# A change to a kernel

A Trainium2 kernel in raw Bass. Each change is traced through the code before it is run; then its result is given, and at the end why.

## The inputs

From the reference program:

~~~python
kernel_name = 'mk_flamingo_gated_d1_seqx_r8_ee8ec2'
~~~

The reference program's inputs, by name, type and shape:

~~~text
x: float32 [32, 128, 128]
ctx_1024: float32 [32, 128, 128]
g_xattn: float32 [1]
g_ffn: float32 [1]
L0_xattn_Wqkv: float32 [128, 384]
L0_xattn_bqkv: float32 [384]
L0_xattn_Wqkv_aux: float32 [128, 384]
L0_xattn_bqkv_aux: float32 [384]
L0_xattn_Wo: float32 [128, 128]
L0_xattn_bo: float32 [128]
L0_xattn_g: float32 [16]
L0_ffn_gate_w: float32 [64, 128]
L0_ffn_gate_bias: float32 [64]
L0_ffn_We_gate: float32 [64, 128, 64]
L0_ffn_We_up: float32 [64, 128, 64]
L0_ffn_We_down: float32 [64, 64, 128]
L0_ffn_Ws_gate: float32 [128, 64]
L0_ffn_Ws_up: float32 [128, 64]
L0_ffn_Ws_down: float32 [64, 128]
~~~

## The kernel

This version passes the check below. Parts that the changes do not touch are left out, as marked.

~~~python
from contextlib import ExitStack
import concourse.bass as bass
from concourse import mybir
F32 = mybir.dt.float32
F32R = mybir.dt.float32r
BF16 = mybir.dt.bfloat16
FP16 = mybir.dt.float16
ALU = mybir.AluOpType
ACT = mybir.ActivationFunctionType
AXX = mybir.AxisListType.X
P = 128
H, DH = 16, 8
PART = 3
Q_AT = (1, 2, 0)
K_AT = (0, 1, 2)
ROWS_S = 6 * DH
SHIFT = 60
# ... lines 18 to 28 stand in the diff
ROUNDS = UNITS // 2
E, F = 64, 64
NG, TG, TK = 8, 4, 8
ROUTE_SCALE = 2.5
LOW, MARK, LOWER, HIGH = -3.0e38, -3.2e38, -3.4e38, 3.0e38
class Map:
    def __init__(self, nc, base, end):
        self.nc, self.at, self.end = nc, base, end
    def __call__(self, name, shape, dt):
        size = {F32: 4, F32R: 4, BF16: 2, FP16: 2}[dt]
        for n in shape[1:]:
            size *= n
        t = self.nc.alloc_sbuf_tensor_at(name, shape, dt, offset=self.at)
        self.at += (size + 31) // 32 * 32
        assert self.at <= self.end, (name, self.at, self.end)
        return t
def wait(eng, sem, value):
    if isinstance(value, int) and value <= 0:
        return
    eng.wait_ge(sem, value)
def wait_tick(nc, sem, value, tick):
    wait(nc.vector, sem, value)
    if not isinstance(value, int):
        nc.vector.tensor_copy(tick[0:1, 1:2], tick[0:1, 0:1])
def build(nc, x, ctx, g_xattn, g_ffn, Wqkv, bqkv, Wqkv_aux, bqkv_aux, Wo, bo, g_head,
          gate_w, gate_bias, We_gate, We_up, We_down, Ws_gate, Ws_up, Ws_down, out):
    NB = x.shape[0]
    CH = 2
    TC = CH * P
    base = (nc.sbuf_base + 63) // 64 * 64
    end = nc.sbuf_usable_end
# ... lines 60 to 65 left out
    with ExitStack() as ctx_:
# ... lines 67 to 102 left out
        cw_base = keep.at
# ... lines 104 to 127 left out
def attention(nc, sem, m, m_cw, psum, v):
# ... lines 129 to 136 left out
    NB, CH, TC = v["NB"], v["CH"], v["TC"]
    gw_in, gbias, xld, g_in, xl_in = v["gw_in"], v["gbias"], v["xld"], v["g_in"], v["xl_in"]
    NC = NB // CH
    BODY = 2 * CH
    LOOPS = NB // BODY
    NST = 3
    NX = 6
    HALF = P // 2
    HH = H // 2
    x2 = [m(f"x2_{i}", [P, CH, P], F32) for i in range(2)]
    late = NC - 3
    stack_q, stack_k = [], []
    for i in range(NST):
        base = m.at
        stack_q.append(m(f"stack_q{i}", [P, HH, CH, P], BF16))
        stack_k.append(m(f"stack_k{i}", [P, HH, CH, 2, P], BF16))
        if i == late % NST:
            m_late = Map(nc, base, m.at)
        if i == (late + 1) % NST:
            hhi_at = base
        if i == (late + 2) % NST:
            hlo_at = base
    kones = m("kones", [P, 4], BF16)
    x_at = m.at
    xin = [m(f"xin{i}", [P, CH, P], F32) for i in range(NX)]
    cin_at = m.at
# ... lines 163 to 171 left out
    xcT_at = m.at
    xcT = [m(f"xcT{i}", [P, 2, TC], F32) for i in range(2)]
# ... lines 174 to 177 left out
    rest = m("rest", [P, TC], F32)
    mid_at = m.at
    V = [m(f"V{i}", [P, 2, CH, H, VW], F32) for i in range(2)]
    prob = [m(f"prob{i}", [P, 2, HPU * P], F32) for i in range(RP)]
    mx = [m(f"mx{i}", [P, 4, HH], F32) for i in range(2)]
    nmax = m("nmax", [P, 8, 2, HH], BF16)
# ... lines 184 to 224 left out
    s_bank, st_bank, o_bank, misc = psum[0:2], psum[2:4], psum[4:6], psum[6:8]
    GR = K * NG
    f_sig_p = s_bank[0][:, 0:K * E]
    f_sc_p = s_bank[0][:, K * E:K * E + 4 * GR].rearrange("p (g e) -> p g e", e=4)
    def spare(first, n):
        return s_bank[1][:, first * GR:(first + n) * GR].rearrange("p (g e) -> p g e", e=n)
    f_top_p, f_low_p, f_mid_b = spare(0, 2), spare(2, 2), spare(4, 2)
    f_tb_p, f_lb_p, f_top_c, f_mid_c, f_pen_p = (spare(6 + n, 1) for n in range(5))
    f_wsum_p = s_bank[1][:, 11 * GR:11 * GR + K]
# ... lines 234 to 247 left out
    qk_ev, ka_ev, v_ev = sem("qk_copied"), sem("ka_copied"), sem("v_ready")
# ... lines 249 to 252 left out
    stk0 = [[sem(f"first_stack_half{a}_loaded{c}") for c in range(CH)] for a in range(2)]
    stk = [[sem(f"stack_half{a}_loaded{i}") for i in range(NST)] for a in range(2)]
    s_mm, mx_ok = sem("scores_for_max"), sem("max_taken")
    nm_neg, nm_hi, nm_ok, nm_mm, nm_ev = (sem(n) for n in (
        "max_negated", "nmax_hi", "nmax_ready", "nmax_transposed", "nmaxT_ready"))
    neg = misc[1][:, P:P + 4 * HH].rearrange("p (e h) -> p e h", h=HH)
    shift, shift_zero = sem("shift_rows_loaded"), sem("shift_rows_cleared")
    stack_clear = sem("stacks_cleared")
    st_mm, p_ok, pv_ok = sem("shifted_scores"), sem("p_ready"), sem("pv_done")
    o_ev, ot_mm, rd_ok, at_ok = sem("o_copied"), sem("o_transposed"), sem("rden_ready"), sem("att_ready")
    at_mm, at_ev, wo_mm = sem("att_transposed"), sem("attT_ready"), sem("wo_done")
    xb_ok, x2_ok = sem("xres_biased"), sem("x2_ready")
    x2_st = v["x2_st"]
    cv_hi, cv_lo = sem("weights_hi_ready"), sem("weights_lo_ready")
    fc_ok, fg_mm, fg_ev = sem("first_consts"), sem("gate_w_transposed"), sem("gate_wT_ready")
    fst_ok, fmv_ok, fvar_ok, frs_ok, fxn_ok = (sem(f"first_{n}") for n in ("stats", "mv", "var", "rstd", "xn"))
    fxt_mm, fhi_ok, fxT_ok, flo_ok = (sem(f"first_{n}") for n in ("x2_transposed", "xhi", "xT", "xlo"))
    flg_mm, fe_ok, fs_ok, frt, frd_ok, frw_ok, fwt_mm = (sem(f"first_{n}") for n in (
        "logits", "exponentials", "sigmoids", "route_step", "route_denominators", "route_weights", "weights_turned"))
    warm_ok = sem("silu_table_warm")
    fwt_ev, fwt_st = sem("first_wT_ready"), sem("first_wT_stored")
    x_v = x.rearrange("(n k) t d -> n t k d", k=CH)
    c_v = ctx.rearrange("(n k) t d -> n t k d", k=CH)
    x2_v = x2d.rearrange("(n k) t d -> n t k d", k=CH)
    q_v = q_d.rearrange("n s (d h) c t -> n (s d) (h c t)", d=DH)
    q0_v = q0_d.rearrange("c s (d h) t -> c (s d) (h t)", d=DH)
    k0_v = k0_d.rearrange("c s (d h) a t -> c (s d) (h a t)", d=DH)
    k_v = k_d.rearrange("n s (d h) c a t -> n (s d) (h c a t)", d=DH)
    SPLITS = 1 + CH
    EACH_E = 10
    FIRST_E = E // LOOPS
    LAST_E = E - FIRST_E - EACH_E * (LOOPS - 3)
    wts_v = wts_d.rearrange("c (p two) t -> c two p t", two=2)
    x2_four = x2d.rearrange("(c k) t d -> c t k d", k=K)
    SPLIT_FROM, LIGHT = 2, NC - 3
    SPLIT_AT = ([(n, c, 0) for n in range(SPLIT_FROM, LIGHT) for c in range(CH)]
# ... lines 289 to 295 stand in the diff
    def pair_lo(q):
        return w_lo[:, :, q, :]
    def pair_hi(q):
        return w_hi[:, q, :, :]
    one = lambda a: a.rearrange("(a n) -> a n", a=1)
    col = lambda a: a.rearrange("(n a) -> n a", a=1)
    def q_of(n):
        own = stack_q[n % NST][:]
        return own if n else own.rearrange("p h c t -> p (h c t)").rearrange("p (c h t) -> p h c t", c=CH, h=HH)
    def k_of(n):
        own = stack_k[n % NST][:]
        return own if n else own.rearrange("p h c a t -> p (h c a t)").rearrange("p (c h a t) -> p h c a t", c=CH, h=HH, a=2)
    def weight_loads(sp):
        sp.dma_start(wqkv[:], v["Wqkv"].rearrange("d (o n) -> d o n", o=3)).then_inc(w_qkv_in, 16)
        sp.dma_start(wqkva[:], v["Wqkv_aux"].rearrange("d (o n) -> d o n", o=3)).then_inc(w_qkv_in, 16)
    def bias_loads(sp):
        turned = lambda a: a.rearrange("(h d a) -> d h a", d=DH, a=1)
        for i, b in enumerate((turned(v["bqkv"][0:P]), turned(v["bqkv"][P:2 * P]), turned(v["bqkv_aux"][P:2 * P]))):
            sp.dma_start(bcol[:, i:i + 1], b, allow_slow_non_contiguous=True).then_inc(c_in, 16)
    def gate_side(eng, a):
        eng.dma_start(gc[:, a:a + 1], v["g_head"].rearrange("(h a b) -> h a b", a=1, b=1).to_broadcast([H, DH, 1])
                      ).then_inc(gate_in, 16)
        bias = (v["bqkv"], v["bqkv_aux"])[a][2 * P:3 * P]
        eng.dma_start(bv[:, a:a + 1], col(bias), allow_slow_non_contiguous=True).then_inc(gate_in, 16)
        eng.dma_start(wo[:, a, :], v["Wo"]).then_inc(wo_in, 16)
    def on_sp(sp):
        def load_x(n):
            wait(sp, x2_ok, CH * (n - NX + 1))
            sp.dma_start(xin[n % NX][:], x_v[n]).then_inc(x_in[n % NX], 16)
            wait(sp, t_ev, n - 1)
# ... lines 326 to 339 left out
        def load_stack_q(n):
            s = n % NST
            wait(sp, st_mm, UNITS * CH * (n - NST + 1))
            wait(sp, q_st[n % 2], 32 * ((n + 1) // 2))
            for half in (1, 0):
                sp.dma_start(stack_q[s][PARTS_AT[half]:PARTS_AT[half] + ROWS_S].rearrange("p h c t -> p (h c t)"),
                             pairs(q_v[n], DH, half, HH * TC)).then_inc(stk[half][s], 16)
        def load_stack_k(n):
            s = n % NST
            wait(sp, st_mm, UNITS * CH * (n - NST + 1))
            wait(sp, k_st[n % 2], 32 * ((n + 1) // 2))
            for half in (1, 0):
                sp.dma_start(stack_k[s][PARTS_AT[half]:PARTS_AT[half] + ROWS_S].rearrange("p h c a t -> p (h c a t)"),
                             pairs(k_v[n], 2 * DH, half, 2 * HH * TC)).then_inc(stk[half][s], 16)
# ... lines 354 to 366 left out
        def load_first(c):
            wait(sp, q_first, 64)
            for half in (1, 0):
                sp.dma_start(q_of(0)[PARTS_AT[half]:PARTS_AT[half] + ROWS_S, :, c].rearrange("p h t -> p (h t)"),
                             pairs(q0_v[c], DH, half, HH * P)).then_inc(stk0[half][c], 16)
            wait(sp, k_first[c], 32)
            for half in (1, 0):
                sp.dma_start(k_of(0)[PARTS_AT[half]:PARTS_AT[half] + ROWS_S, :, c].rearrange("p h a t -> p (h a t)"),
                             pairs(k0_v[c], 2 * DH, half, 2 * HH * P)).then_inc(stk0[half][c], 16)
# ... lines 376 to 420 left out
        def body(g, last):
            for j in range(2):
# ... lines 423 to 425 left out
                if n + 4 < NC:
                    load_x(n + 4)
                if not last:
                    if n == 0:
                        sp.wait_ge(stack_clear, NST)
# ... lines 431 to 434 left out
                elif not last and j == 0:
                    expert_weights(g, 0)
                    expert_weights(g, 1)
                if not last:
# ... lines 439 to 441 left out
                if n + 3 < NC:
# ... lines 443 to 458 left out
        sp.wait_ge(lo_ok, SPLITS * NC)
        for i in range(2):
            sp.wait_ge(q_st[i], 32 * (NC // 2 - 1 + i))
            sp.wait_ge(k_st[i], 32 * (NC // 2 - 1 + i))
# ... lines 463 to 467 left out
        store_x2(NC - 1, 1)
    def on_pool(pool):
# ... lines 470 to 493 left out
        def split(n, half, c):
            e, i = SPLITS * n + half * (c + 1), n % 2
            at = slice(0, TC) if half == 0 else slice(c * TC, (c + 1) * TC)
            src = (full_q[:].rearrange("p c t -> p (c t)"), full_k[:].rearrange("p c a t -> p (c a t)"))[half][:, at]
            hi, mid, low = ((parts_q, parts_k)[half][i][:, (Q_AT, K_AT)[half][s], at] for s in range(PART))
            unit = ones[:, 0:1].to_broadcast([P, TC])
            wait(pool, (qk_ev, ka_ev)[half], n + 1)
            if n == 2 and half == 0:
                wait(pool, q_first, 64)
            elif n == 2:
# ... lines 504 to 514 left out
        def splits(n):
            if 2 < n < NC - 1:
# ... lines 517 to 522 left out
        def clear_shift(b):
            n, c = b // CH, b % CH
            wait(pool, st_mm, UNITS * (b + 1))
            none = zero[64:68, 0:1].unsqueeze(1).to_broadcast([4, HH, P // 2])
            pool.tensor_tensor(q_of(n)[64:68, :, c, :].bitcast(F32), none, none,
# ... lines 528 to 534 left out
        def clear_v(i):
            pool.memset(V[i][:], 0.0).then_inc(v_zero, 1)
            pool.wait_ge(v_zero, 3 * i + 1)
            pool.memset(V[i][:, 0, :, :, DH], 1.0).then_inc(v_zero, 1)
            pool.memset(V[i][:, 1, :, :, 2 * DH + 1], 1.0).then_inc(v_zero, 1)
# ... lines 540 to 577 left out
        def weights_done(n):
            return sum(at[0] <= n for at in SPLIT_AT)
        def body(g, left):
            for j in range(2):
                n, b = 2 * g + j, BODY * g + CH * j
                if 0 < n and b - 1 + CH * NST < NB:
# ... lines 584 to 588 left out
                if n == NC - 2:
                    pool.wait_ge(st_mm, UNITS * b)
# ... lines 591 to 597 left out
                if b + CH * NST < NB:
# ... lines 599 to 601 left out
                if n + 3 < NC:
# ... lines 603 to 607 left out
    def on_act(act):
# ... lines 609 to 618 left out
        def clear_stack_q(i):
            return act.activation(stack_q[i][:].rearrange("p h c t -> p (h c t)").bitcast(F32),
                                  zero[:, 0:1].to_broadcast([P, HH * TC // 2]), ACT.Copy)
        def clear_last_stack():
            act.wait_ge(kones_rows, 1)
            clear_stack_q(NST - 1)
            for a in range(2):
                one_col = kones[:, 2 * a:2 * a + 2].bitcast(F32).unsqueeze(1).unsqueeze(1).to_broadcast([P, HH, CH, P // 2])
                ins = act.activation(stack_k[NST - 1][:, :, :, a, :].bitcast(F32), one_col, ACT.Copy)
# ... lines 628 to 636 left out
        def copy_qk(n):
            wait(act, qk_mm, n + 1)
            wait(act, lo_ok, SPLITS * n)
            for o, t in ((0, full_q[:]), (1, full_k[:, :, 0, :])):
                ins = act.activation(t, misc[0][:, o * TC:(o + 1) * TC].rearrange("p (c t) -> p c t", c=CH),
                                     ACT.Identity, bias=bcol[:, o:o + 1])
            ins.then_inc(qk_ev, 1)
        def copy_first_ka(n):
            wait(act, ka_mm, n + 1)
            act.activation(full_k[:, :, 1, :], misc[0][:, 0:TC].rearrange("p (c t) -> p c t", c=CH),
                           ACT.Identity, bias=bcol[:, 2:3]).then_inc(ka_ev, 1)
        def copy_v(n, i):
            wait(act, v_mm, n + 1)
            for a in range(2):
                c0 = a * (DH + 1)
                ins = act.activation(V[i][:, a, :, :, c0:c0 + DH],
                                     misc[0][:, a * TC:(a + 1) * TC].rearrange("p (c h d) -> p c h d", h=H, d=DH),
                                     ACT.Copy)
            ins.then_inc(v_ev, 1)
        def shift_rows(b):
            wait(act, nm_ev, b + 1)
            act.dma_start(q_of(b // CH)[SHIFT:SHIFT + 8, :, b % CH, :], nmaxT[:]).then_inc(shift, 16)
        def exps(b, r):
            pair = ROUNDS * b + r
            wait(act, st_mm, 2 * (pair + 1))
            wait(act, pv_ok, 2 * (pair + 1 - RP))
            act.activation(prob[pair % RP][:].rearrange("p u k -> p (u k)"), wide[:], ACT.Exp,
                           scale=scale).then_inc(p_ok, 1)
# ... lines 665 to 671 left out
        def copy_o(b, par):
            wait(act, pv_ok, UNITS * (b + 1))
            wait(act, ot_mm, b)
            act.activation(osb[:].rearrange("p u q -> p (u q)"), o_bank[par][:], ACT.Copy).then_inc(o_ev, 1)
        def copy_att(b, par):
            wait(act, at_mm, b + 1)
            wait(act, wo_mm, b)
            act.activation(attT[:].rearrange("p a q -> p (a q)"), o_bank[par][:, 0:2 * P], ACT.Copy).then_inc(at_ev, 1)
        def high_of(q):
            act.activation(pair_hi(q), pair_raw(q), ACT.Copy).then_inc(cv_hi, 1)
        def first_gate():
            act.wait_ge(fg_mm, 1)
            act.activation(gwT[:], misc[0][:, 0:E], ACT.Copy).then_inc(fg_ev, 1)
# ... lines 685 to 695 left out
        def first_exp():
            act.wait_ge(flg_mm, 1)
            act.activation(f_sig[:].rearrange("p k e -> p (k e)"), misc[0][:, 0:K * E], ACT.Exp,
                           scale=-1.0).then_inc(fe_ok, 1)
# ... lines 700 to 714 left out
        copy_v(0, 0)
        evac_t(2, 0)
        clear_last_stack()
        copy_qk(2)
        shift_rows(0)
        def body(g, left):
            last, before_last = left == 0, left == 1
            for k in range(BODY):
                b, n, i, odd = BODY * g + k, 2 * g + k // CH, k // CH, k % CH
                first = b == 0
                more = not (last and i == 1)
                for r in range(ROUNDS):
                    exps(b, r)
                    if r == 0 and not first:
                        copy_o(b - 1, 1 - odd)
                    if (n, odd, r) in SPLIT_AT:
                        q = SPLIT_AT.index((n, odd, r))
                        if 2 * q + 1 < E - LAST_E:
                            act.wait_ge(w_in[0], 16 * 4 * (1 + max(0, -((FIRST_E - 2 * q - 2) // EACH_E))))
                        if q == NP - 1:
                            act.wait_ge(w_zero, 3)
                            act.wait_ge(w_in[1], 16 * 3)
                        if q == (E - LAST_E) // 2:
                            act.wait_ge(w_in[2], 16 * 4)
                        high_of(q)
                    if r == 0 and not (last and k == BODY - 1):
                        shift_rows(b + 1)
                    if last and k == 0:
                        if r < 2:
                            first_norm(r)
# ... lines 745 to 755 stand in the diff
                    if odd and r == 1 and n + 3 < NC:
                        copy_qk(n + 3)
                    if r == 2 and not first:
                        copy_att(b - 1, 1 - odd)
                    if not odd and r == 2 and n + 3 < NC:
                        evac_t(n + 3, 1 - i)
                    if odd and r == 2 and n + 4 < NC:
# ... lines 763 to 769 stand in the diff
        body(LOOPS - 2, 1)
        body(LOOPS - 1, 0)
        act.wait_ge(warm_ok, 1)
        act.activation(warm[:], zero[:], ACT.Silu).then_inc(warm_ok, 1)
        return copy_o, copy_att
    def on_dve(dve):
        nc.vector.memset(nmax[:], 0.0)
        nc.vector.memset(tick[:], 0.0).then_inc(cstep_v, 1)
        def shift_rows_of_k():
            dve.wait_ge(ident_ok, 1)
            by_source = ident[:, SHIFT:SHIFT + 8].rearrange("p (f a s) -> p a f s", f=2, a=2)
            for c in range(4):
                ins = nc.vector.tensor_reduce(kones[:, c:c + 1], by_source[:, c // 2], mybir.AxisListType.XY, ALU.max)
            ins.then_inc(kones_rows, 1)
            dve.wait_ge(kones_rows, 1)
        def clear_stack(i):
            for a in range(2):
                one_col = kones[:, 2 * a:2 * a + 2].bitcast(F32).unsqueeze(1).to_broadcast([P, HH * CH, P // 2])
                ins = nc.vector.tensor_copy(stack_k[i][:].rearrange("p h c a t -> p (h c) a t")[:, :, a, :].bitcast(F32), one_col)
            ins.then_inc(stack_zero, 1)
        def gate_consts():
            dve.wait_ge(cstep_a, 1)
            nc.vector.tensor_scalar(ge[:], ge[:], 1.0, None, ALU.add).then_inc(cstep_v, 1)
            dve.wait_ge(cstep_v, 2)
            nc.vector.reciprocal(gc[:], ge[:]).then_inc(cstep_v, 1)
            dve.wait_ge(cstep_v, 3)
            nc.vector.tensor_scalar(gc[:, 0:1], gc[:, 0:1], -1.0, 1.0, ALU.mult, ALU.add).then_inc(cstep_v, 1)
        def bias_row():
            dve.wait_ge(bo_mm, 1)
            dve.wait_ge(tanh_ok, 2)
            nc.vector.scalar_tensor_tensor(out=bo_row[:], in0=misc[1][:, 0:P], scalar=1.0, in1=bo_row[:],
                                           op0=ALU.mult, op1=ALU.add).then_inc(cstep_v, 1)
            dve.wait_ge(cstep_v, 5)
            nc.vector.tensor_scalar(bo_row[:], bo_row[:], tg_x[:, 0:1], None, ALU.mult).then_inc(bo_ok, 1)
        def norm_sums(n):
            wait(dve, x_in[n % NX], 32 * (n // NX + 1))
            for c in range(CH):
                ins = nc.vector.bn_stats(stats[:, c, :], xin[n % NX][:, c, :])
            ins.then_inc(stats_ok, 1)
        def norm_mean(n):
            wait(dve, stats_ok, n + 1)
            wait(dve, xn_ok, n)
            for c in range(CH):
                ins = nc.vector.bn_aggr(mv[:, c, :], stats[:, c, :])
            ins.then_inc(mv_ok, 1)
        def norm_stats(n):
            norm_sums(n)
            norm_mean(n)
            wait(dve, mv_ok, n + 1)
            nc.vector.tensor_scalar(var[:], mv[:, :, 1], EPS, None, ALU.add).then_inc(var_ok, 1)
        def norm(n):
            wait(dve, rstd_ok, n + 1)
            wait(dve, t_mm, n)
            for c in range(CH):
# ... lines 824 to 836 stand in the diff
            wait(dve, nm_mm, b)
            wait(dve, t_ev, turned)
            nc.vector.tensor_scalar(neg, mx[par][:], -1.0, None, ALU.mult).then_inc(nm_neg, 1)
            wait(dve, nm_neg, b + 1)
            nc.vector.tensor_copy(nmax[:, 0:4, 0, :], neg).then_inc(nm_hi, 1)
            wait(dve, nm_hi, b + 1)
            nc.vector.tensor_tensor(nmax[:, 0:4, 1, :], neg, nmax[:, 0:4, 0, :], ALU.subtract).then_inc(nm_ok, 1)
        def evac_nmax(b):
            wait(dve, nm_mm, b + 1)
            wait(dve, shift, 16 * b)
            nc.vector.tensor_copy(nmaxT[:], misc[1][0:4 * H, 0:P // 2].bitcast(BF16)).then_inc(nm_ev, 1)
        def copy_ka(n):
            wait(dve, ka_mm, n + 1)
            nc.vector.tensor_scalar(full_k[:, :, 1, :], misc[0][:, 0:TC].rearrange("p (c t) -> p c t", c=CH),
                                    bcol[:, 2:3], None, ALU.add).then_inc(ka_ev, 1)
        def normalise(b, par):
            wait(dve, ot_mm, b + 1)
            wait(dve, at_mm, b)
            o = o_bank[par][:].rearrange("q (h e) -> q h e", e=VW)
            nc.vector.reciprocal(rden[:], o[:, :, DH:2 * DH + 2:DH + 1]).then_inc(rd_ok, 1)
            wait(dve, rd_ok, b + 1)
            nc.vector.tensor_tensor(
                att[:].rearrange("q a h d -> q h a d"),
                o[:, :, 0:2 * (DH + 1)].rearrange("q h (a e) -> q h a e", a=2)[:, :, :, 0:DH],
                rden[:].unsqueeze(3).to_broadcast([P, H, 2, DH]), ALU.mult).then_inc(at_ok, 1)
        def residual(b, n, i, odd):
            wait(dve, wo_mm, b + 1)
            wait(dve, xb_ok, n + 1)
            if not odd:
                wait(dve, x2_st[i], 8 * (n - i))
            nc.vector.scalar_tensor_tensor(out=x2[i][:, odd, :], in0=o_bank[odd][:, 0:P], scalar=tg_x[:, 0:1],
                                           in1=xin[n % NX][:, odd, :], op0=ALU.mult, op1=ALU.add).then_inc(x2_ok, 1)
# ... lines 869 to 886 left out
        def first_route(part):
# ... lines 888 to 891 left out
            if part == 0:
                dve.wait_ge(fe_ok, 1)
# ... lines 894 to 896 left out
            if part == 1:
# ... lines 898 to 900 left out
                for h, to in ((0, sp), (1, f_sc_s[:])):
                    tt(to.rearrange("p (k g) e -> p k g e", k=K), logit[:, :, :, h], bias[:, :, :, h],
# ... lines 903 to 977 left out
                tt(f_wnorm[:], f_wsel[:], f_wsum_p.unsqueeze(2).to_broadcast([P, K, E]), ALU.mult).then_inc(frw_ok, 1)
        def split(n, i, half, c):
            e = SPLITS * n + half * (c + 1)
            at = slice(0, TC) if half == 0 else slice(c * TC, (c + 1) * TC)
            src = (full_q[:].rearrange("p c t -> p (c t)"), full_k[:].rearrange("p c a t -> p (c a t)"))[half][:, at]
            rem = rest[:]
            hi, mid, low = ((parts_q, parts_k)[half][i][:, (Q_AT, K_AT)[half][s], at] for s in range(PART))
            wait(dve, (qk_ev, ka_ev)[half], n + 1)
            nc.vector.tensor_copy(hi, src).then_inc(hi_ok, 1)
            wait(dve, hi_ok, e + 1)
            wait(dve, lo_ok, e)
            nc.vector.tensor_tensor(rem, src, hi, ALU.subtract).then_inc(rest_ok, 1)
            wait(dve, rest_ok, e + 1)
            nc.vector.tensor_copy(mid, rem).then_inc(mid_ok, 1)
            wait(dve, mid_ok, e + 1)
            nc.vector.tensor_tensor(low, rem, mid, ALU.subtract).then_inc(lo_ok, 1)
        norm_stats(0)
        norm(0)
        shift_rows_of_k()
        clear_stack(0)
        norm_stats(1)
        norm(1)
        clear_stack(1)
        split(0, 0, 0, 0)
        split(0, 0, 1, 0)
        split(0, 0, 1, 1)
        norm_stats(2)
        split(1, 1, 0, 0)
        norm(2)
        gate_consts()
# ... lines 1008 to 1018 stand in the diff
            last = left == 0
            for k in range(BODY):
                b, n, i, odd = BODY * g + k, 2 * g + k // CH, k // CH, k % CH
# ... lines 1022 to 1039 stand in the diff
                        normalise(b - 1, 1 - odd)
                    if u == 5 and odd and n + 3 < NC:
                        copy_ka(n + 3)
                    if u == 5 and not odd and n + 4 < NC:
# ... lines 1044 to 1054 stand in the diff
                            first_route(part)
        for g in range(LOOPS - 2):
            body(g, 2)
        body(LOOPS - 2, 1)
        body(LOOPS - 1, 0)
        return normalise, residual
    def on_pe(pe):
        def transposes(n, i):
            wait(pe, xn_ok, n + 1)
            wait(pe, x_in[n % NX], 32 * (n // NX + 1))
            for c in range(CH):
                nc.tensor.transpose(misc[1][:, c * P:(c + 1) * P], xn[:, c, :], ident[:])
            for c in range(CH):
                ins = nc.tensor.transpose(misc[1][:, TC + c * P:TC + (c + 1) * P], cin[i][:, c, :], ident[:])
            ins.then_inc(t_mm, 1)
        def project_qk(n, i):
            wait(pe, t_ev, n + 1)
            for o in range(2):
                ins = nc.tensor.matmul(misc[0][:, o * TC:(o + 1) * TC], wqk[:, o, :], xcT[i][:, 0, :],
                                       start=True, stop=True)
            ins.then_inc(qk_mm, 1)
        def project_ka(n, i):
            wait(pe, qk_ev, n + 1)
            nc.tensor.matmul(misc[0][:, 0:TC], wqk[:, 2, :], xcT[i][:, 1, :],
                             start=True, stop=True).then_inc(ka_mm, 1)
        def project_v(n, i, a):
            for c in range(CH):
                o = (a * CH + c) * P
                ins = nc.tensor.matmul(misc[0][:, o:o + P], xcT[i][:, a, c * P:(c + 1) * P],
# ... lines 1084 to 1128 stand in the diff
            wait(pe, o_ev, b + 1)
            for r in range(4):
                ins = nc.tensor.transpose(o_bank[par][:, r * P:(r + 1) * P], osb[:, r, :], ident[:])
            ins.then_inc(ot_mm, 1)
        def turn_att(b, par):
            wait(pe, at_ok, b + 1)
            for a in range(2):
                ins = nc.tensor.transpose(o_bank[par][:, a * P:(a + 1) * P], att[:, a].rearrange("q h d -> q (h d)"),
                                          ident[:])
            ins.then_inc(at_mm, 1)
        def out_proj(b, par):
            wait(pe, at_ev, b + 1)
            o = o_bank[par][:, 0:P]
            nc.tensor.matmul(o, attT[:, 0, :], wo[:, 0, :], start=True, stop=False)
            nc.tensor.matmul(o, attT[:, 1, :], wo[:, 1, :], start=False, stop=True).then_inc(wo_mm, 1)
        def turn_max(b):
            wait(pe, nm_ok, b + 1)
            nc.tensor.transpose(misc[1][:, 0:P // 2].bitcast(BF16),
                                nmax[:].rearrange("p e s h -> p (e s h)"), ident_bf[:]).then_inc(nm_mm, 1)
        def first_turn_gate():
            pe.wait_ge(g_in, 32)
            pe.wait_ge(v_ev, NC - 1)
# ... lines 1151 to 1156 stand in the diff
            ins.then_inc(fxt_mm, 1)
        def first_logits():
            pe.wait_ge(fxT_ok, 1)
            pe.wait_ge(flo_ok, 1)
            for k in range(K):
                ins = nc.tensor.matmul(misc[0][:, k * E:(k + 1) * E], f_xT[:, k * P:(k + 1) * P], gwT[:],
# ... lines 1163 to 1169 stand in the diff
            ins.then_inc(fwt_mm, 1)
        def bias_of_v():
            pe.wait_ge(wo_ok, 4)
            pe.wait_ge(kones_ok, 4)
            for half in range(2):
                ins = nc.tensor.matmul(misc[1][:, 0:P], ones[:], wob[:, half, :], start=half == 0, stop=half == 1)
            ins.then_inc(bo_mm, 1)
        pe.wait_ge(ident_ok, 1)
        transposes(0, 0)
        pe.wait_ge(wqk_ok, 3)
        project_qk(0, 0)
        transposes(1, 1)
        project_ka(0, 0)
        pe.wait_ge(ka_ev, 1)
        project_qk(1, 1)
        project_ka(1, 1)
        pe.wait_ge(ka_ev, 2)
        project_v(0, 0, 0)
# ... lines 1188 to 1203 stand in the diff
            for k in range(BODY):
                b, n, i, odd = BODY * g + k, 2 * g + k // CH, k // CH, k % CH
                first, second = b == 0, b < 2
                more = not (last and i == 1)
# ... lines 1208 to 1225 stand in the diff
                        wait(pe, nm_ev, b + 2)
                        bias_of_v()
                    if r == 2 and not odd and n + 3 < NC:
                        wait(pe, nm_ev, b + 2)
                        if first:
                            pe.wait_ge(bo_ok, 1)
                        transposes(n + 3, 1 - i)
                    if r == 2 and odd and n + 3 < NC:
# ... lines 1234 to 1239 stand in the diff
                        elif not first:
                            weighted(b - 1, 1 - odd, u + UNITS - LAG, n if odd else n - 1, i if odd else 1 - i)
# ... lines 1242 to 1266 stand in the diff
        body(LOOPS - 2, 1)
        body(LOOPS - 1, 0)
        for u in range(LAG):
            weighted(NB - 1, 1, u + UNITS - LAG, NC - 1, 1)
        return turn_o, turn_att, out_proj
    late_tiles = dict(xn=f_xn, xT=f_xT, wT=f_wT, stats=f_stats, mv=f_mv, var=f_var, rstd=f_rstd, mhalf=f_mhalf,
                      sc_s=f_sc_s, top_s=f_top_s, low_s=f_low_s, low_b=f_low_b, tb_s=f_tb_s, lb_s=f_lb_s,
                      low_c=f_low_c, low_d=f_low_d, pen_s=f_pen_s, gs=f_gs, gtop=f_gtop, grest=f_grest,
                      masked=f_masked, best=f_best, rep=f_rep, wsum=f_wsum, negm=f_negm, nshift=f_shift)
    return dict(late_tiles=late_tiles, hhi_at=hhi_at, hlo_at=hlo_at, mid_at=mid_at, x_at=x_at, cin_at=cin_at,
                xcT_at=xcT_at, fwt_ev=fwt_ev, fwt_st=fwt_st, x2_ok=x2_ok, attention_sp=on_sp, attention_pool=on_pool,
                attention_act=on_act, attention_dve=on_dve, attention_pe=on_pe)
def experts(nc, sem, psum, v):
    tick = v["tick"]
    x2d, out, ident, tg_f = v["x2d"], v["out"], v["ident"], v["tg_f"]
    w_lo, w_hi = v["w_lo"], v["w_hi"]
    gwT, wts_d = v["gwT"], v["wts_d"]
    NEX, NP, NB = v["NEX"], v["NP"], v["NB"]
    gbias, xl_in, cw_in, cwb, GP = v["gbias"], v["xl_in"], v["cw_in"], v["cwb"], v["GP"]
    K = 4
    T = K * P
    NCH = NB // K
    LOOPS = NCH // 2
    LAG = 4
    GROUPS = NP // GP
    EPG = E // NG
    RS, RH = 3, 6
    xld = v["xld"]
    t_ = v["late_tiles"]
    xn, xT, wT, stats, mv, var, rstd, mhalf = (t_[n] for n in ("xn", "xT", "wT", "stats", "mv", "var", "rstd", "mhalf"))
# ... lines 1297 to 1300 left out
    def room(at, size):
        return Map(nc, at, at + size)
# ... lines 1303 to 1343 left out
    def on_sp(sp):
# ... lines 1345 to 1366 left out
        def body(g, last):
            for j in range(2):
                c = 2 * g + j
                first = isinstance(c, int) and c == 0
                more = not (last and j == 1)
                for gr in range(2, GROUPS):
                    load_cwb(c, gr, (GROUPS * j + gr) % 2)
                    if gr == F_GROUP:
# ... lines 1375 to 1377 left out
                        if not last:
                            load_norm(c + 2)
                if more:
# ... lines 1381 to 1390 left out
    def on_pool(pool):
# ... lines 1392 to 1405 left out
        def body(g, last):
            for j in range(2):
                c = 2 * g + j
                for q in range(NP):
                    hidden(NP * c + q, q, j, g)
                    if q == P_ROOT and not (last and j == 1):
# ... lines 1412 to 1416 left out
    def on_act(act, copy_o, copy_att):
# ... lines 1418 to 1454 left out
        def body(g, last):
            for j in range(2):
                c = 2 * g + j
                first = isinstance(c, int) and c == 0
                more = not (last and j == 1)
                for q in range(NP):
# ... lines 1461 to 1470 left out
                    if more:
# ... lines 1472 to 1486 left out
    def on_dve(dve, normalise, residual):
# ... lines 1488 to 1508 left out
        def route(c, i, part):
# ... lines 1510 to 1513 left out
            if part == 0:
# ... lines 1515 to 1517 left out
                for h, to in ((0, sp), (1, sc_s[:])):
                    tt(to.rearrange("p (k g) e -> p k g e", k=K), logit[:, :, :, h], bias[:, :, :, h],
# ... lines 1520 to 1613 left out
        def body(g, last):
            for j in range(2):
                c = 2 * g + j
                first = isinstance(c, int) and c == 0
                more = not (last and j == 1)
                for q in range(NP):
# ... lines 1620 to 1629 left out
                    if more:
# ... lines 1631 to 1643 left out
    def on_pe(pe, turn_o, turn_att, out_proj):
# ... lines 1645 to 1669 left out
        def three(bank, w, mh, ml, first, last):
            nc.tensor.matmul(bank, w[0], mh, start=first, stop=False)
            nc.tensor.matmul(bank, w[1], mh, start=False, stop=False)
            return nc.tensor.matmul(bank, w[0], ml, start=False, stop=last)
# ... lines 1674 to 1684 left out
        def body(g, last):
            for j in range(2):
                c = 2 * g + j
                first = isinstance(c, int) and c == 0
                more = not (last and j == 1)
                for q in range(NP):
                    n, k = NP * c + q, NP * j + q
                    if q == P_WT and more:
# ... lines 1693 to 1700 left out
                    if first and q == 2:
                        out_proj(NB - 1, 1)
# ... lines 1703 to 1708 left out
                    elif not first:
                        down(n - LAG, k - LAG, q - LAG + NP, 1 - j)
                    if q == F_TURN and not first:
                        if more:
                            wait(pe, sig_ok, c + 1)
                        turn_y(c - 1)
                    if more:
# ... lines 1716 to 1752 left out
~~~

## The check

Each version is built for the chip and then run in the instruction-level simulator with its race detector on. The run must end, and the outputs must be finite and agree with the reference within bounds. A version can fail by a data race, a semaphore race, a deadlock, NaN or inf, wrong values, a read of memory that it has not written, or a refusal by the build. The simulator fills memory that was never written with NaN and refuses most reads of bytes that still belong to an earlier tile. The race detector takes semaphore waits and drains, with what follows from them, as order. Queue order serves between TensorE's matmuls and transposes, except in the row-tile case below; on another engine it does not order a compute instruction's write after an earlier compute instruction's read, whatever the distance. It also counts as data races, when nothing orders them, two engines on one PSUM bank and 32-partition quadrant, reads included; two matmuls from different row tiles of one tiling mode into one bank and quadrant; and two Pool instructions in which different Q7 cores both read or both write the same 16 partitions, the cores being counted from each operand's start partition. A wait on an engine's compute instruction covers its earlier compute instructions. Most reads of SBUF or PSUM bytes last written under another tensor's name are refused, padding included.

## Change 1, to the kernel above

~~~diff
--- before.py
+++ after.py
@@ -18,11 +18,9 @@
 PARTS_AT = (0, 68)
 SCORE_ROWS = ((0, ROWS_S), (64, 68 + ROWS_S))
 SHIFTED_ROWS = ((0, 64), (64, 68 + ROWS_S))
-S_HEAD = (10, 12, 14, 0, 2, 4, 6, 8)
 VW = 32
 RP = 2
 LAG = 2
-AHEAD = 7
 EPS = 1e-5
 HPU = 4
 UNITS = 2 * H // HPU
@@ -289,7 +287,7 @@
                 + [(n, c, r) for n in range(LIGHT, NC - 1) for c in range(CH) for r in (0, 3)]
                 + [(NC - 1, 0, 1), (NC - 1, 0, 2), (NC - 1, 1, 0)])
     assert len(SPLIT_AT) == NP
-    ROUTE_AT = {(2, 1): (0,), (2, 3): (1, 2), (2, 4): (3, 4, 5), (2, 5): (6, 7), (2, 6): (8, 9), (2, 7): (10, 11), (3, 0): (12, 13)}
+    ROUTE_AT = {(2, 1): (0,), (2, 3): (1, 2), (2, 4): (3, 4, 5), (2, 5): (6, 7), (2, 6): (8, 9), (3, 0): (10, 11), (3, 1): (12,), (3, 2): (13,)}
     STATS_AT = ((2, 5), (2, 7), (3, 1))
     def pair_raw(q):
         return w_raw[:, :, q, :]
@@ -745,11 +743,11 @@
                         if r == 3:
                             first_operand()
                             first_xT()
-                    if last and k == 1 and r == 1:
+                    if last and k == 1 and r == 2:
                         first_exp()
                     if first and r == 1:
                         norm(3)
-                    if (odd, r) == ((1, 3) if last else (0, 1)) and more:
+                    if (odd, r) == (0, 1) and more:
                         if first:
                             act.wait_ge(v_zero, 6)
                         copy_v(n + 1, (i + 1) % 2)
@@ -763,7 +761,7 @@
                         norm(n + 4)
                     if before_last and k == 3 and r == 3:
                         first_gate()
-                    if last and k == 3 and r == 2:
+                    if last and k == 3 and r == 3:
                         first_wT()
         for g in range(LOOPS - 2):
             body(g, 2)
@@ -824,13 +822,12 @@
                 ins = nc.vector.tensor_scalar(xn[:, c, :], xin[n % NX][:, c, :], mv[:, c, 0:1], rstd[:, c:c + 1],
                                               ALU.subtract, ALU.mult)
             ins.then_inc(xn_ok, 1)
-        def maxima(b, par, u):
-            wait(dve, s_mm, UNITS * b + u + 1)
-            if u == 0:
+        def maxima(b, par, r, f):
+            wait(dve, s_mm, 2 * (ROUNDS * b + r) + f + 1)
+            if r == 0 and f == 0:
                 wait(dve, nm_ok, b - 1)
-            f, h = S_HEAD[u] // HH, S_HEAD[u] % HH
-            nc.vector.tensor_reduce(mx[par][:, 2 * f:2 * f + 2, h:h + 2].rearrange("p a h -> p h a"),
-                                    s_bank[u % 2][:].rearrange("p (h a k) -> p h a k", h=2, a=2),
+            nc.vector.tensor_reduce(mx[par][:, 2 * f:2 * f + 2, 2 * r:2 * r + 2].rearrange("p a h -> p h a"),
+                                    s_bank[f].rearrange("p (h a k) -> p h a k", h=2, a=2),
                                     AXX, ALU.max).then_inc(mx_ok, 1)
         def minus_max(b, par, turned):
             wait(dve, mx_ok, UNITS * (b + 1))
@@ -1008,11 +1005,11 @@
         split(1, 1, 1, 0)
         split(1, 1, 1, 1)
         for u in range(UNITS):
-            maxima(0, 0, u)
+            maxima(0, 0, u // 2, u % 2)
         minus_max(0, 0, 3)
         evac_nmax(0)
-        for u in range(AHEAD):
-            maxima(1, 1, u)
+        for u in range(UNITS):
+            maxima(1, 1, u // 2, u % 2)
             if u == 4:
                 copy_ka(2)
         def body(g, left):
@@ -1022,18 +1019,17 @@
                 first = b == 0
                 one_more, two_more = not (last and k == BODY - 1), not (last and k >= BODY - 2)
                 for u in range(UNITS):
-                    if u + AHEAD < UNITS:
-                        if one_more:
-                            maxima(b + 1, 1 - odd, u + AHEAD)
-                    elif two_more:
-                        maxima(b + 2, odd, u + AHEAD - UNITS)
-                    if u == UNITS - AHEAD - 1 and one_more:
+                    if u == 0 and one_more:
                         minus_max(b + 1, 1 - odd, min(n + 3 + odd, NC))
+                    if two_more:
+                        maxima(b + 2, odd, u // 2, u % 2)
                     if u == 1 and one_more:
                         evac_nmax(b + 1)
                     if u == 1 and first:
                         norm_sums(3)
                         norm_mean(3)
+                    if u == 1 and odd and n + 4 < NC:
+                        norm_mean(n + 4)
                     if u == 3 and first:
                         bias_row()
                     if u == 3 and not first:
@@ -1044,11 +1040,9 @@
                         norm_sums(n + 4)
                     if u == 7 and not first:
                         residual(b - 1, *((n, i, 0) if odd else (n - 1, 1 - i, 1)))
-                    if u == 7 and not odd and n + 4 < NC:
-                        norm_mean(n + 4)
                     if left == 1 and (k, u) in STATS_AT:
                         first_stats(STATS_AT.index((k, u)))
-                    if last and k == 0 and u == 7:
+                    if last and k == 1 and u == 1:
                         first_lo()
                     if last and k >= 2:
                         for part in ROUTE_AT.get((k, u), ()):
@@ -1084,45 +1078,53 @@
                                        (wqkv, wqkva)[a][:, 2, :], start=True, stop=True)
             if a == 1:
                 ins.then_inc(v_mm, 1)
-        def scores(b, u, j):
+        def head_of(r, j):
+            f, e = j % 2, j // 2
+            return HH * f + 2 * (r ^ f) + e
+        def scores(b, r, e, f):
             n, c, s = b // CH, b % CH, b // CH % NST
-            h = S_HEAD[u] + j
-            if (c == 0 or n == 0) and j == 0 and u in (0, 3):
+            if (c == 0 or n == 0) and r == 0 and e == 0:
                 if n == 0:
-                    wait(pe, stk0[h // HH][c], 32)
+                    wait(pe, stk0[f][c], 32)
                 else:
-                    wait(pe, stk[h // HH][s], 32 * ((n - 1) // NST + 1 if s else n // NST))
-            if u == 0 and j == 0:
+                    wait(pe, stk[f][s], 32 * ((n - 1) // NST + 1 if s else n // NST))
+            if r == 0 and e == 0 and f == 0:
                 wait(pe, shift_zero, CH if n == NST else b - CH * NST + 1)
-            if j == 0:
-                wait(pe, mx_ok, UNITS * b + u - 1)
-            at = slice(*SCORE_ROWS[h // HH])
-            ins = nc.tensor.matmul(s_bank[u % 2][:, j * TC:(j + 1) * TC], q_of(n)[at, h % HH, c, :],
-                                   k_of(n)[at, h % HH, c].rearrange("p a t -> p (a t)"), start=True, stop=True)
-            if j == 1:
+            if e == 0:
+                wait(pe, mx_ok, 2 * (ROUNDS * b + r) - 1 + f)
+            at = slice(*SCORE_ROWS[f])
+            ins = nc.tensor.matmul(s_bank[f][:, e * TC:(e + 1) * TC], q_of(n)[at, 2 * r + e, c, :],
+                                   k_of(n)[at, 2 * r + e, c].rearrange("p a t -> p (a t)"), start=True, stop=True)
+            if e == 1:
                 ins.then_inc(s_mm, 1)
+        def round_of_scores(b, r):
+            for e in range(2):
+                for f in range(2):
+                    scores(b, r, e, f)
         def shifted(b, u, j):
             n, c = b // CH, b % CH
-            a, h = u % 2, (u // 2) * HPU + j
+            a, r = u % 2, u // 2
+            f, e, at_half = j % 2, j // 2, head_of(r, j) % HH
             if u == 0 and j == 0:
                 wait(pe, shift, 16 * (b + 1))
-            if j == 0 and u % 2 == 0:
-                wait(pe, p_ok, ROUNDS * b + u // 2)
-            at = slice(*SHIFTED_ROWS[h // HH])
-            ins = nc.tensor.matmul(st_bank[u % 2][:, j * P:(j + 1) * P], k_of(n)[at, h % HH, c, a, :],
-                                   q_of(n)[at, h % HH, c, :], start=True, stop=True)
+            if j == 0 and a == 0:
+                wait(pe, p_ok, ROUNDS * b + r)
+            at = slice(*SHIFTED_ROWS[f])
+            ins = nc.tensor.matmul(st_bank[f][:, (2 * a + e) * P:(2 * a + e + 1) * P], k_of(n)[at, at_half, c, a, :],
+                                   q_of(n)[at, at_half, c, :], start=True, stop=True)
             if j == HPU - 1:
                 ins.then_inc(st_mm, 1)
         def weighted(b, par, u, n, i):
-            a, h0 = u % 2, (u // 2) * HPU
+            a, r = u % 2, u // 2
             if u == 0:
                 wait(pe, v_ev, n + 1)
                 wait(pe, x2_ok, b - 1)
             if u % 2 == 0:
                 wait(pe, p_ok, ROUNDS * b + u // 2 + 1)
             for j in range(HPU):
-                ins = nc.tensor.matmul(o_bank[par][VW * j:VW * (j + 1), (u // 2) * P:(u // 2 + 1) * P],
-                                       V[i][:, a, par, h0 + j, :], prob[(ROUNDS * b + u // 2) % RP][:, u % 2, j * P:(j + 1) * P],
+                h = head_of(r, j)
+                to = o_bank[par][VW * (h % HPU):VW * (h % HPU + 1), (h // HPU) * P:(h // HPU + 1) * P]
+                ins = nc.tensor.matmul(to, V[i][:, a, par, h, :], prob[(ROUNDS * b + u // 2) % RP][:, j % 2, (2 * a + j // 2) * P:(2 * a + j // 2 + 1) * P],
                                        start=a == 0, stop=a == 1)
             ins.then_inc(pv_ok, 1)
         def turn_o(b, par):
@@ -1151,6 +1153,7 @@
             nc.tensor.transpose(misc[0][:, 0:E], gw_in[:], ident[0:E, 0:E]).then_inc(fg_mm, 1)
         def first_turn_x():
             pe.wait_ge(fg_ev, 1)
+            pe.wait_ge(v_ev, NC)
             pe.wait_ge(fxn_ok, 2)
             for k in range(K):
                 ins = nc.tensor.transpose(misc[0][:, k * P:(k + 1) * P], f_xn[:, k, :], ident[:])
@@ -1163,7 +1166,7 @@
                                        start=True, stop=True)
             ins.then_inc(flg_mm, 1)
         def first_turn_w():
-            pe.wait_ge(v_ev, NC)
+            pe.wait_ge(fe_ok, 1)
             pe.wait_ge(frw_ok, 1)
             for k in range(K):
                 ins = nc.tensor.transpose(misc[0][0:E, k * P:(k + 1) * P], f_wnorm[:, k, :], ident[:])
@@ -1188,16 +1191,14 @@
         project_v(0, 0, 1)
         wait(pe, t_ev, 2)
         transposes(2, 0)
-        for u in range(UNITS):
-            scores(0, u, 0)
-            scores(0, u, 1)
+        for r in range(ROUNDS):
+            round_of_scores(0, r)
         pe.wait_ge(v_ev, 1)
         project_qk(2, 0)
         turn_max(0)
-        for u in range(AHEAD):
-            scores(1, u, 0)
-            scores(1, u, 1)
-            if u == 3:
+        for r in range(ROUNDS):
+            round_of_scores(1, r)
+            if r == 1:
                 project_ka(2, 0)
         def body(g, left):
             last, before_last = left == 0, left == 1
@@ -1208,18 +1209,10 @@
                 one_more, two_more = not (last and k == BODY - 1), not (last and k >= BODY - 2)
                 for r in range(ROUNDS):
                     for u in (2 * r, 2 * r + 1):
-                        if u + AHEAD < UNITS:
-                            ahead = (b + 1, u + AHEAD) if one_more else None
-                        else:
-                            ahead = (b + 2, u + AHEAD - UNITS) if two_more else None
-                        shifted(b, u, 0)
-                        if ahead:
-                            scores(*ahead, 0)
-                        shifted(b, u, 1)
-                        shifted(b, u, 2)
-                        if ahead:
-                            scores(*ahead, 1)
-                        shifted(b, u, 3)
+                        for j in range(HPU):
+                            shifted(b, u, j)
+                    if two_more:
+                        round_of_scores(b + 2, r)
                     if r == 1 and not first:
                         turn_o(b - 1, 1 - odd)
                     if r == 1 and first:
@@ -1234,6 +1227,8 @@
                         project_ka(n + 3, 1 - i)
                     if r == 2 and not first:
                         turn_att(b - 1, 1 - odd)
+                    if r == 3 and not first:
+                        out_proj(b - 1, 1 - odd)
                     for u in (2 * r, 2 * r + 1):
                         if u >= LAG:
                             weighted(b, odd, u - LAG, n, i)
@@ -1242,25 +1237,22 @@
                     if r == 0 and odd and n + 3 < NC:
                         wait(pe, v_ev, n + 2)
                         project_qk(n + 3, 1 - i)
-                    if (odd, r) == ((1, 2) if last else (0, 0)) and more:
+                    if (odd, r) == (0, 0) and more:
+                        wait(pe, ka_ev, min(n + 3, NC))
                         if last:
-                            pe.wait_ge(fe_ok, 1)
-                        else:
-                            wait(pe, ka_ev, min(n + 3, NC))
+                            pe.wait_ge(fg_ev, 1)
                         project_v(n + 1, (i + 1) % 2, 0)
                         project_v(n + 1, (i + 1) % 2, 1)
                     if r == 0 and one_more:
                         wait(pe, nm_ev, b + 1)
                         turn_max(b + 1)
-                    if r == 3 and not first:
-                        out_proj(b - 1, 1 - odd)
                     if before_last and k == 3 and r == 2:
                         first_turn_gate()
                     if last and k == 0 and r == 2:
                         first_turn_x()
-                    if last and k == 1 and r == 0:
+                    if last and k == 1 and r == 1:
                         first_logits()
-                    if last and k == 3 and r == 1:
+                    if last and k == 3 and r == 2:
                         first_turn_w()
         for g in range(LOOPS - 2):
             body(g, 2)
~~~

### Trace

1. Hunks in order.
 - `S_HEAD` and `AHEAD` go.
 - `ROUTE_AT` moves parts 10 to 13 later.
 - ACT: `first_exp` moves from r 1 to r 2, the last `copy_v` from (1,3) to (0,1), `first_wT` from r 2 to r 3.
 - DVE: `maxima` takes (r, f), reads `s_bank[f]` and writes `mx`; the prologue does eight maxima for block 1; `minus_max` precedes `maxima(b + 2)`; `norm_mean(n + 4)` moves to odd u 1; `first_lo` moves to k 1, u 1.
 - PE: `scores`, `shifted` and `weighted` use new head orders over `s_bank`, `st_bank`, `prob` and `o_bank`; waits on `v_ev`, `fe_ok` and `fg_ev` move; `out_proj` precedes `weighted` in r 3; the last `project_v`, `first_logits` and `first_turn_w` move.

2. Heads in `scores`. f=0 reads rows 0 to 47 and f=1 rows 64 to 115, two row tiles. The output is `s_bank[f][:, e * TC:(e + 1) * TC]`, so each row tile owns a bank, which suits the Trainium skill's PSUM page: two row tiles must not write one bank and quadrant together. Column block e holds head `2 * r + e` with keys (a, t). `maxima` reads "(h a k)" with h=e and writes `mx[2f:2f+2, 2r:2r+2]` turned to (h, a). Output [P,2,2] matches the input reduced over k, and r 0..3 with f 0..1 fills all 4 x 8 entries.

3. Counts on `s_mm` and `mx_ok`. Issue order is e0f0, e0f1, e1f0, e1f1, so a round gives `s_mm` 2R+1 for f=0 and 2R+2 for f=1, with R = 4b+r. `maxima` waits for 2R+f+1. Refilling bank f needs maxima (R-1, f), the (2(R-1)+f+1)th, and `2 * (ROUNDS * b + r) - 1 + f` is that number. At b=0, r=0 the values are -1 and 0, which `wait` skips; at b=1, r=0 they are 7 and 8. They agree.

4. Are stack loads awaited before the first read by each half? `r == 0 and e == 0` waits on `stk0[f][c]` or `stk[f][s]` for each f. `shift_zero` is awaited at f=0, ahead of f=1, which reads cleared rows 64 to 67. For n > 0 and c=1 the c=0 wait stands earlier on the queue. Shift rows of block b+2 are written only after its `nm_ev`, which follows all its maxima, so scores cannot meet them.

5. `shifted` and `exps`. `head_of(r, j)` is 8f + 2(r^f) + e, giving 0,10,1,11; 2,8,3,9; 4,14,5,15; 6,12,7,13: each head once. Destination is `st_bank[f]`, column 2a+e, again one row tile per bank. The a=0 wait `p_ok >= 4b + r` frees both banks before either is refilled. `st_mm` rises on the j=3 matmul; TensorE matmuls complete in order by the Trainium skill's TensorE page, and a wait covers earlier instructions, so f=0 is covered. `exps` waits for 2(pair+1), two increments per round.

6. `weighted`. `prob` index 0 is `st_bank[0]`; it reads `[:, j % 2, (2 * a + j // 2) * P ...]`, the f and 2a+e of step 5, with `V[i][:, a, par, h, :]`. Output goes to quadrant h%4, column h//4, the layout `copy_o` and `normalise` expect. Could one start clear another's bits between a=0 and a=1? In round 0, heads 0,10,1,11 use quadrants 0,2,1,3; round 1, heads 2,8,3,9 use 2,0,3,1. Four different quadrants each time, so the a=1 matmul finds its bits set. The `r ^ f` term ensures this.

7. Prologue. DVE reaches `copy_ka(2)` after `maxima(1, 1, 2, 0)`, which needs `scores(1, 2, ...)`, issued after `project_ka(2, 0)`. That waits for `qk_ev` 3 from ACT's `copy_qk(2)`, not queued behind `shift_rows(0)`. No cycle.

8. Steady slot b. PE r 0: `shifted(b, 0..1)`, `scores(b + 2, 0)`, tail of `weighted`, then `turn_max(b + 1)`. DVE u 0: `minus_max(b + 1)` needs `mx_ok` 8(b+2), all produced in the slot before (block 1's in the prologue); u 1: second maxima of round 0, then `evac_nmax(b + 1)`. Scores precede `turn_max`, so DVE is never held by an instruction behind its own result. Is `mx[odd]` free for block b+2? `wait(dve, nm_ok, b - 1)`, called with b+2, demands b+1, meaning `minus_max(b)` is complete.

9. `norm_mean(n + 4)` at odd u 1 waits for `stats_ok` n+5 (even slot, u 5) and `xn_ok` n+4. ACT's `norm(n + 4)`, which depends on it, comes at odd r 2. Nothing ahead of it on DVE waits for that ACT work. Is `stats` rewritten by the next `norm_sums` while `bn_aggr` reads? In the next even slot DVE first waits on its own later `nm_neg` and `rd_ok`, which cover it. In slot 0, `norm_mean(3)` is followed by `bias_row`'s `cstep_v` wait before `norm_sums(4)`.

10. `out_proj` in r 3 waits for `at_ev` b. ACT's `copy_att(b - 1)` stands in r 2 behind `exps(b, 2)`, whose `pv_ok` 2(4b+1) is met by weighted units 0 and 1 in PE's r 1. `turn_att` in PE r 2 waits for `normalise`, queued behind round 1's maxima. All precede r 3.

11. Last body, misc[0]. `first_turn_gate` is read by `first_gate` at before-last k 3, r 3. `project_v(NC - 1)` then waits for `ka_ev` NC and `fg_ev` 1. `copy_v` at r 1 gives `v_ev` NC, which `first_turn_x` (r 2) now awaits. `first_logits` waits for `fxT_ok` and `flo_ok`; `first_lo` runs on DVE at k 1, u 1, after PE's r 0 work and before PE's r 1 logits need it. `first_exp` at ACT r 2 follows. `first_turn_w` waits for `fe_ok` and `frw_ok`, replacing the removed `v_ev`. V[1] is overwritten after `v_mm`, behind the last `weighted` of chunk NC-3.

12. Routing scratch lies in `s_bank`. The final scores, block NB-1, come in k 1, and DVE consumes all eight maxima there before part 0 at (2,1). Part 13 at (3,2) lets PE proceed at k 3, r 2; DVE up to u 2 waits for nothing later on PE. `first_wT` at r 3 follows.

13. Is `s_bank[f].rearrange(...)`, without `[:]`, accepted? The creation of `psum` is left out. Access patterns and tensors are both shown taking `rearrange`, so no printed line refuses it; a small doubt remains.

14. No race, cycle or wrong mapping was found. The riskiest new access is the interleaved two-row-tile writing of scores, closed by `s_bank[f]` with the `- 1 + f` wait; next come the `weighted` quadrants, closed by `r ^ f`. The forecast is a pass, with residual risk in the unprinted `first_*` bodies and step 13.

Verdict before the run: it passes the check (chance of passing: 83 in 100).

### Result

The version passed the check. It also gave the right result on a Trainium2 chip.

## Why change 1 passed

A near version failed with a data race:

~~~text
PsumBankConflict: PSUM bank conflict (core 0): PE WRITE(bank4) and the earlier Activation READ(bank4) both use PSUM bank 6, partitions 0-31, and nothing orders them: the earlier instruction is Activation instruction #344 and engine PE is only synchronized with Activation instructions through #342.
Prior Instruction I-3610 : ACT Activation wait:S[gate_w_transposed]>=1 out=[dt.float32@gwT_62_set:[[64, 128], [1, 64]]] in=[dt.float32@bank4_set+1024:[[2048, 128], [1, 64]], 0, 1, 0] func=ActivationFunctionType.Copy  update:S[gate_wT_ready]++1
[cut]
~~~

From that version to this one:

~~~diff
--- before.py
+++ after.py
@@ -1240,4 +1240,6 @@
                     if (odd, r) == (0, 0) and more:
                         wait(pe, ka_ev, min(n + 3, NC))
+                        if last:
+                            pe.wait_ge(fg_ev, 1)
                         project_v(n + 1, (i + 1) % 2, 0)
                         project_v(n + 1, (i + 1) % 2, 1)
~~~

The place where the near version broke is `misc[0]`, which is `psum[6]`, when the last `project_v` moves up to the first slot of the last body.

In the slot before, `first_turn_gate` writes the transposed gate weights to `misc[0][:, 0:E]` and ACT's `first_gate` reads them: `act.activation(gwT[:], misc[0][:, 0:E], ACT.Copy).then_inc(fg_ev, 1)`. `project_v(NC - 1, ...)` then writes the same bank. The wait on `ka_ev` for `min(n + 3, NC)`, here NC, is met by DVE's `copy_ka` and says nothing about that ACT read.

The near version lacked `pe.wait_ge(fg_ev, 1)`. Its message names bank 6, partitions 0-31, a PE write against Activation instruction #344, the copy into `gwT` that updates `gate_wT_ready`, with PE synchronized only through #342. The PE instruction itself is cut from the print, so `project_v` is the likely writer, from the differing lines.

The rule, from the stated check and the PSUM page, is that two engines on one bank and quadrant must be ordered, reads included. The added wait orders exactly this pair. In the kernel before the change, `project_v` sat at `(1, 2)` behind `pe.wait_ge(fe_ok, 1)`, and `first_turn_x` had already waited on `fg_ev`.

The trace in hindsight. The forecast was right. Step 11 decided it: it has the gate transpose read by `first_gate` and `project_v(NC - 1)` waiting for "`fg_ev` 1". It opens by naming `misc[0]`, but it did not spell out that `ka_ev` alone would leave the two unordered, and step 14 ranked the score banks as riskier.

Recounted and agreeing: the refill values 7 and 8 at b=1, r=0, the sixteen heads of step 5, and the round 0 and 1 quadrants of step 6.

The pass settles step 13's doubt: `s_bank[f].rearrange(...)` builds. Steps 11 and 12 rested partly on unprinted `first_*` bodies.

To carry over. When a matmul group is moved earlier into a PSUM bank that another engine empties, find the last read of that bank and check that a wait kept before the group covers that read, not just some other engine's copy.
